# A change to a kernel

A Trainium2 kernel in raw Bass. Each change is traced through the code before it is run; then its result is given, and at the end why.

## The inputs

From the reference program:

~~~python
kernel_name = 'mk_xattn_ffn_d1_seqx_r8_0d5e2b'
~~~

The reference program's inputs, by name, type and shape:

~~~text
x: float32 [4, 256, 256]
ctx_512: float32 [4, 256, 64]
L0_xattn_W_k: float32 [64, 64]
L0_xattn_b_k: float32 [64]
L0_xattn_ln_gamma: float32 [256]
L0_xattn_ln_beta: float32 [256]
L0_ffn_router_w: float32 [32, 256]
L0_ffn_router_b: float32 [32]
L0_ffn_gate_w: float32 [32, 192, 256]
L0_ffn_up_w: float32 [32, 192, 256]
L0_ffn_down_w: float32 [32, 256, 192]
L0_ffn_shared_gate_w: float32 [192, 256]
L0_ffn_shared_up_w: float32 [192, 256]
L0_ffn_shared_down_w: float32 [256, 192]
~~~

## The kernel

This version passes the check below.

~~~python
from contextlib import ExitStack
import concourse.bass as bass
from concourse import mybir
F32 = mybir.dt.float32
BF16 = mybir.dt.bfloat16
I32 = mybir.dt.int32
U32 = mybir.dt.uint32
ALU = mybir.AluOpType
ACT = mybir.ActivationFunctionType
AX = mybir.AxisListType
P = 128
B, S, H = 4, 256, 256
D = 64
NE, TOPK, I = 32, 4, 192
ROUTED_SCALE = 1.8
T = B * S
NT = T // P
TB = S // P
HALF = NT // 2
RSQRT_BITS = 0x5F3759DF
HC = H // P
GU = 2 * I
ROUTES = T * TOPK
PAIRS = NE // 2
HALF_ROWS = 64
SPILL_PAIRS = 15
OFTEN = 4
SPILL_SLOTS = 64
TILES = NE + SPILL_SLOTS // 2
SLOTS = 8
RING = 8
LEAD = 3
GROUP = 4
SHARED = NE
LATE = 20
I0, I1 = 128, 64
LN_EPS, SIM_EPS = 1e-5, 1e-6
SIM_SCALE = float(H) ** -0.5
def build(nc, x, ctxT, wkT, bk, gamma, beta, routerT, router_b, w_gu, w_da, w_db, out):
    es = ExitStack()
    with es:
        def sb(name, shape, dt=F32):
            return es.enter_context(nc.sbuf_tensor(name, shape, dt))
        def pb(name):
            return es.enter_context(nc.psum_tensor(name, [P, 512], F32))
        def sem(name):
            return es.enter_context(nc.semaphore(name))
        rows_d = nc.dram_tensor("rows_d", [T, H], F32, kind="Internal").ap()
        y_d = nc.dram_tensor("y_d", [ROUTES + TILES * P, H], F32, kind="Internal").ap()
        wgu = sb("wgu", [P, (NE + 1) * HC * GU])
        wda = sb("wda", [P, (NE + 1) * H])
        wdb = sb("wdb", [P, PAIRS + 1, H])
        SCRATCH = (NE - LATE) * HC * GU
        at = [0]
        def scratch(parts, words, dt=F32):
            a = wgu[0:parts, LATE * HC * GU + at[0]:LATE * HC * GU + at[0] + words]
            at[0] += words
            assert at[0] <= SCRATCH
            return a if dt == F32 else a.bitcast(dt)
        ctxT_s = scratch(D + 1, T)
        wkT_s = scratch(D + 1, D)
        kvT = scratch(D, T)
        kv = scratch(P, NT * D)
        outT = scratch(D, T)
        gam = scratch(P, S)
        bet = scratch(P, S)
        z1 = scratch(P, 2 * S).rearrange("p (b s) -> p b s", b=2)
        z2 = scratch(P, NT * S).rearrange("p (k s) -> p k s", k=NT)
        logits = scratch(P, NT * NE).rearrange("p (k e) -> p k e", k=NT)
        stats = scratch(P, NT * 6).rearrange("p (k s) -> p k s", k=NT)
        mv_s = scratch(P, NT * 2).rearrange("p (k s) -> p k s", k=NT)
        rs_s = scratch(P, NT)
        newton = scratch(P, 3 * HALF).rearrange("p (v k) -> p v k", v=3)
        at[0] = 0
        NC = NT * TOPK
        oh = scratch(P, NC * NE // 2, BF16)
        prod = scratch(P, NC * NE)
        eqj = scratch(P, NC * TILES // 2, BF16)
        lists = scratch(P, NC * 2 * TILES // 2, BF16)
        eqr = scratch(P, NC * P // 2, BF16)
        cum = scratch(P, (NT + 1) * NE).rearrange("p (k e) -> p k e", k=NT + 1)
        slot = scratch(P, NT * NE).rearrange("p (k e) -> p k e", k=NT)
        slot_a = scratch(P, NT * NE).rearrange("p (k e) -> p k e", k=NT)
        slot_b = scratch(P, NT * NE).rearrange("p (k e) -> p k e", k=NT)
        over_i = scratch(P, NE, I32)
        over_f = scratch(P, NE)
        pre = scratch(P, 2 * (16 + NE)).rearrange("p (b e) -> p b e", b=2)
        jump = scratch(P, NE)
        place = scratch(P, NC)
        place_i = scratch(P, 3 * NC, I32).rearrange("p (v n) -> p v n", v=3)
        place_f = scratch(P, 2 * NC).rearrange("p (v n) -> p v n", v=2)
        idx_pk = scratch(P, 2 * TILES).rearrange("p (v j) -> p v j", v=2)
        idx_a = scratch(P, TILES)
        idx_b = scratch(P, TILES)
        slot_e = scratch(P, SPILL_SLOTS)
        oh4 = oh.rearrange("p (k c e) -> p k c e", k=NT, c=TOPK)
        hits = prod.bitcast(BF16).rearrange("p (s e) -> p s e", s=SPILL_SLOTS)
        prod4 = prod.rearrange("p (k c e) -> p k c e", k=NT, c=TOPK)
        prod3 = prod.rearrange("p (n e) -> p n e", n=NC)
        eqj3 = eqj.rearrange("p (n j) -> p n j", n=NC)
        lists4 = lists.rearrange("p (n v j) -> p n v j", n=NC, v=2)
        eqr3 = eqr.rearrange("p (n r) -> p n r", n=NC)
        xres = sb("xres", [P, NT, H])
        xn = sb("xn", [P, NT, H])
        xnT = sb("xnT", [P, HC, T])
        rt_w = sb("rt_w", [P, HC, NE])
        rt_b = sb("rt_b", [1, NE])
        ones_row = sb("ones_row", [1, P])
        ident = sb("ident", [P, P])
        lower = sb("lower", [P, P], BF16)
        ones = sb("ones", [P, P], BF16)
        iota_f = sb("iota_f", [P, P])
        iota_b = sb("iota_b", [P, P], BF16)
        pcol = sb("pcol", [P, 1])
        dummy = sb("dummy_row", [P, TILES])
        tile_no = sb("tile_no", [P, NT, TOPK], BF16)
        mv = sb("mv", [P, NT, 2])
        rs = sb("rs", [P, NT])
        nmax = sb("nmax", [P, NT])
        esum = sb("esum", [P, NT])
        rsum = sb("rsum", [P, NT])
        top = sb("top", [P, NT, 8])
        topi = sb("topi", [P, NT, 8], U32)
        w4 = sb("w4", [P, NT, TOPK])
        wsum = sb("wsum", [P, NT])
        idxf = sb("idxf", [P, NT, TOPK])
        idx = sb("idx", [P, TILES + 2 * LEAD], I32)
        to = sb("to", [P, TILES], I32)
        from_k = sb("from_k", [P, TILES], I32)
        slot_ei = sb("slot_ei", [P, SPILL_SLOTS], I32)
        spills = sb("spills", [P, 1], I32)
        xg = [xn[:, u, :] for u in range(RING)]
        xgT = sb("xgT", [P, 2, HC, P])
        sg = sb("sg", [P, 2, I])
        h = sb("h", [P, 2 * I])
        hT = sb("hT", [P, 4 * P])
        y = sb("y", [P, 4, H])
        landing = wgu[:, 0:NC * H].rearrange("p (k c h) -> p k c h", k=NT, c=TOPK)
        ps_x = [pb(f"ps_x{n}") for n in range(2)]
        ps_g = [pb(f"ps_g{n}") for n in range(2)]
        ps_h = [pb(f"ps_h{n}") for n in range(2)]
        ps_y = [pb(f"ps_y{n}") for n in range(2)]
        x_in = [sem(f"x_in{n}") for n in range(2)]
        ctx_in, affine_in, router_in = sem("ctx_in"), sem("affine_in"), sem("router_in")
        w_shared = sem("w_shared")
        w_group = [sem(f"w_group{n}") for n in range(LATE // GROUP)]
        w_pair = [sem(f"w_pair{n}") for n in range((NE - LATE) // 2)]
        w_slot = [sem(f"w_slot{n}") for n in range(SLOTS)]
        dve_const, pool_const = sem("dve_const"), sem("pool_const")
        xn_ready = sem("xn_ready")
        xT_done, xT_copied = sem("xT_done"), sem("xT_copied")
        kvT_done, kv_done, kv_copied = sem("kvT_done"), sem("kv_done"), sem("kv_copied")
        oT_done, oT_copied = sem("oT_done"), sem("oT_copied")
        sim_done, sim_read, z_ready, exp_done = sem("sim_done"), sem("sim_read"), sem("z_ready"), sem("exp_done")
        x2_ready, logit_done, logit_copied = sem("x2_ready"), sem("logit_done"), sem("logit_copied")
        top_ready, wexp_done, rows_in = sem("top_ready"), sem("wexp_done"), sem("rows_in")
        oh_ready, rank_done = sem("oh_ready"), sem("rank_done")
        eqj_ready, tile_part, places_ready, idx_done = sem("eqj_ready"), sem("tile_part"), sem("places_ready"), sem("idx_done")
        idx_ready, spill_ready = sem("idx_ready"), sem("spill_ready")
        dve_step, pool_step = sem("dve_step"), sem("pool_step")
        s_gu, s_silu, s_mul, s_hT, s_hTc, s_dn, s_sum = (
            sem(n) for n in ("s_gu", "s_silu", "s_mul", "s_hT", "s_hTc", "s_dn", "s_sum"))
        r_xT, r_xTc, r_gu, r_silu, r_mul, r_hT, r_hTc, r_dn, r_y = (
            sem(n) for n in ("r_xT", "r_xTc", "r_gu", "r_silu", "r_mul", "r_hT", "r_hTc", "r_dn", "r_y"))
        gathered = [sem(f"gathered{n}") for n in range(RING)]
        scattered = [sem(f"scattered{n}") for n in range(4)]
        y_in, final, out_done = [sem(f"y_in{n}") for n in range(NT)], sem("final"), sem("out_done")
        def w_up(e, c):
            return wgu[:, (e * HC + c) * GU:(e * HC + c + 1) * GU]
        def w_up_all(e):
            return wgu[:, e * HC * GU:(e + 1) * HC * GU]
        def w_down0(e):
            return wda[:, e * H:(e + 1) * H]
        def w_down1(e):
            at = e % 2 * I1
            return wdb[at:at + I1, e // 2, :]
        def spill_down1(s, n):
            at = s % 2 * I1
            return wdb[at:at + I1, 2 * (s % SLOTS) + n, :]
        shared_h = [h[:, n * I:(n + 1) * I] for n in range(2)]
        shared_hT0 = [hT[:, 2 * n * P:(2 * n + 1) * P] for n in range(2)]
        shared_hT1 = [hT[0:I1, (2 * n + 1) * P:(2 * n + 2) * P] for n in range(2)]
        h_first = [h[:, 0:I0], h[:, I0:2 * I0]]
        h_rest = [h[:, 2 * I0:2 * I0 + I1], h[:, 2 * I0 + I1:2 * I]]
        hT_first = [hT[:, 0:P], hT[:, P:2 * P]]
        hT_rest = [hT[0:I1, 2 * P:3 * P], hT[I1:2 * I1, 2 * P:3 * P]]
        block = es.enter_context(nc.Block())
        @block.sync
        def _(sp):
            xv = x.rearrange("(k p) h -> p k h", p=P)
            sp.dma_start(xres[:, 0:4, :], xv[:, 0:4, :]).then_inc(x_in[0], 16)
            sp.dma_start(ctxT_s[0:D, :], ctxT).then_inc(ctx_in, 16)
            sp.dma_start(wkT_s[0:D, :], wkT).then_inc(ctx_in, 16)
            sp.dma_start(wkT_s[D:D + 1, :], bk).then_inc(ctx_in, 16)
            sp.dma_start(xres[:, 4:8, :], xv[:, 4:8, :]).then_inc(x_in[1], 16)
            sp.dma_start(gam, gamma.to_broadcast([P, S])).then_inc(affine_in, 16)
            sp.dma_start(bet, beta.to_broadcast([P, S])).then_inc(affine_in, 16)
            sp.dma_start(rt_w[:, :, :], routerT).then_inc(router_in, 16)
            sp.dma_start(rt_b[:, :], router_b).then_inc(router_in, 16)
            by_pair = w_db[:, 0:NE * H].rearrange("i (m t h) -> i m t h", t=2, h=H)
            def load_group(g):
                a, b, done = g * GROUP, (g + 1) * GROUP, w_group[g]
                sp.dma_start(wgu[:, a * HC * GU:b * HC * GU], w_gu[:, a * HC * GU:b * HC * GU]).then_inc(done, 16)
                sp.dma_start(wda[:, a * H:b * H], w_da[:, a * H:b * H]).then_inc(done, 16)
                for t in range(2):
                    sp.dma_start(wdb[t * I1:(t + 1) * I1, a // 2:b // 2, :], by_pair[:, a // 2:b // 2, t, :]).then_inc(done, 16)
            sp.dma_start(w_up_all(SHARED), w_gu[:, SHARED * HC * GU:(SHARED + 1) * HC * GU]).then_inc(w_shared, 16)
            sp.dma_start(w_down0(SHARED), w_da[:, SHARED * H:(SHARED + 1) * H]).then_inc(w_shared, 16)
            sp.dma_start(w_down1(SHARED), w_db[:, SHARED * H:(SHARED + 1) * H]).then_inc(w_shared, 16)
            for g in range(LATE // GROUP):
                load_group(g)
            rv = rows_d.rearrange("(k p) h -> p k h", p=P)
            for n in range(2):
                sp.wait_ge(x2_ready, 4 * n + 4)
                sp.dma_start(rv[:, 4 * n:4 * n + 4, :], xn[:, 4 * n:4 * n + 4, :]).then_inc(rows_in, 16)
            sp.wait_ge(idx_done, 1)
            sp.wait_ge(spill_ready, 1)
            for e in range(LATE, NE):
                sp.wait_ge(r_dn, e - LATE + 1)
                done = w_pair[(e - LATE) // 2]
                sp.dma_start(w_up_all(e), w_gu[:, e * HC * GU:(e + 1) * HC * GU]).then_inc(done, 16)
                sp.dma_start(w_down0(e), w_da[:, e * H:(e + 1) * H]).then_inc(done, 16)
                sp.dma_start(w_down1(e), w_db[:, e * H:(e + 1) * H]).then_inc(done, 16)
            def load_spill(s):
                slot = s % SLOTS
                for n in range(2):
                    sp.wait_ge(r_dn, max(4 * slot + 4, NE - LATE + 2 * s + n + 1) if s < SLOTS else NE + s - SLOTS + 1)
                    e = nc.sync.value_load(slot_ei[0:1, 2 * s + n:2 * s + n + 1], min_val=0, max_val=NE - 1)
                    sp.dma_start(w_up_all(4 * slot + 2 * n), w_gu[:, bass.ds(e * (HC * GU), HC * GU)]).then_inc(w_slot[slot], 16)
                    sp.dma_start(w_down0(4 * slot + 2 * n), w_da[:, bass.ds(e * H, H)]).then_inc(w_slot[slot], 16)
                    sp.dma_start(spill_down1(s, n), w_db[:, bass.ds(e * H, H)]).then_inc(w_slot[slot], 16)
            n_pairs = nc.sync.value_load(spills[0:1, 0:1], min_val=0, max_val=SPILL_PAIRS)
            def spill_loads(first, end):
                for q in range(first, end):
                    with sp.If(n_pairs > q):
                        load_spill(2 * q)
                        load_spill(2 * q + 1)
            spill_loads(0, OFTEN)
            with sp.If(n_pairs > OFTEN):
                spill_loads(OFTEN, SPILL_PAIRS)
            for u in range(4):
                sp.wait_ge(scattered[u], ((n_pairs * 2 + (2 * PAIRS + 3 - u)) >> 2) * 16)
            yv = y_d[0:ROUTES, :].rearrange("(k c p) h -> p k c h", p=P, c=TOPK)
            for k in range(NT):
                sp.dma_start(landing[:, k, :, :], yv[:, k, :, :]).then_inc(y_in[k], 16)
            for u in range(RING):
                sp.wait_ge(gathered[u], ((n_pairs * 2 + (2 * (PAIRS + LEAD) + RING - 1 - u)) >> 3) * 16)
            ov = out.rearrange("(k p) h -> p k h", p=P)
            for q in range(4):
                sp.wait_ge(final, 2 * q + 2)
                sp.dma_start(ov[:, 2 * q:2 * q + 2, :], xres[:, 2 * q:2 * q + 2, :]).then_inc(out_done, 16)
            sp.wait_ge(out_done, 64)
        @block.gpsimd
        def _(pool):
            g = nc.gpsimd
            g.memset(ident[:, :], 0.0).then_inc(pool_step, 1)
            g.memset(lower[:, :], 1.0).then_inc(pool_step, 1)
            g.memset(ones[:, :], 1.0)
            pool.wait_ge(pool_step, 2)
            g.affine_select(out=ident[:, :], in_=ident[:, :], compare_op=ALU.not_equal, fill=1.0,
                            base=0, pattern=[[-1, P]], channel_multiplier=1)
            g.affine_select(out=lower[:, :], in_=lower[:, :], compare_op=ALU.is_gt, fill=0.0,
                            base=0, pattern=[[1, P]], channel_multiplier=-1)
            g.iota(iota_f[:, :], pattern=[[1, P]], base=0, channel_multiplier=0, allow_small_or_imprecise_dtypes=True)
            g.iota(iota_b[:, :], pattern=[[1, P]], base=0, channel_multiplier=0, allow_small_or_imprecise_dtypes=True)
            g.iota(pcol[:, :], pattern=[[0, 1]], base=0, channel_multiplier=1, allow_small_or_imprecise_dtypes=True)
            g.iota(dummy[:, :], pattern=[[P, TILES]], base=ROUTES + P, channel_multiplier=1, allow_small_or_imprecise_dtypes=True)
            g.iota(idx[:, TILES:TILES + 2 * LEAD], pattern=[[0, 2 * LEAD]], base=0, channel_multiplier=1)
            g.iota(tile_no[:, :, :], pattern=[[TOPK, NT], [1, TOPK]], base=1, channel_multiplier=0,
                   allow_small_or_imprecise_dtypes=True).then_inc(pool_const, 1)
            pool.wait_ge(eqj_ready, 1)
            g.tensor_tensor(lists4[:, :, 1, :], eqj3, tile_no[:, :, :].rearrange("p k c -> p (k c)").unsqueeze(2)
                            .to_broadcast([P, NC, TILES]), ALU.mult).then_inc(tile_part, 1)
            def gather(j):
                g.indirect_dma_start(xg[j % RING], None, rows_d, bass.IndirectOffsetOnAxis(ap=idx[:, j:j + 1], axis=0)).then_inc(
                    gathered[j % RING], 16)
            def scatter(j):
                pool.wait_ge(r_y, j + 1)
                g.indirect_dma_start(y_d, bass.IndirectOffsetOnAxis(ap=to[:, j:j + 1], axis=0), y[:, j % 4, :], None).then_inc(
                    scattered[j % 4], 16)
            def pair(m):
                scatter(2 * m)
                scatter(2 * m + 1)
                gather(2 * (m + LEAD))
                gather(2 * (m + LEAD) + 1)
            pool.wait_ge(rows_in, 16 * 2)
            pool.wait_ge(idx_ready, 1)
            for j in range(2 * LEAD):
                gather(j)
            for m in range(PAIRS):
                pair(m)
            pool.wait_ge(spill_ready, 1)
            n_pairs = g.value_load(spills[0:1, 0:1], min_val=0, max_val=SPILL_PAIRS)
            def spill_pairs(first, end):
                for q in range(first, end):
                    with pool.If(n_pairs > q):
                        pair(PAIRS + q)
            spill_pairs(0, OFTEN)
            with pool.If(n_pairs > OFTEN):
                spill_pairs(OFTEN, SPILL_PAIRS)
        @block.scalar
        def _(act):
            a = nc.scalar
            for n in range(2):
                act.wait_ge(kvT_done, n + 1)
                a.activation(kvT[:, n * 512:(n + 1) * 512], ps_h[n][0:D, :], ACT.Copy).then_inc(kv_copied, 1)
            act.wait_ge(kv_done, 1)
            a.activation(kv, ps_y[0][:, :], ACT.Copy).then_inc(kv_copied, 1)
            def copy_xT(n):
                k = n % NT
                act.wait_ge(xT_done, n + 1)
                a.activation(xnT[:, :, k * P:(k + 1) * P], ps_x[n % 2][:, 0:HC * P].rearrange("p (c t) -> p c t", c=HC),
                             ACT.Copy).then_inc(xT_copied, 1)
            def copy_outT(b):
                act.wait_ge(oT_done, b + 1)
                a.activation(outT[:, b * S:(b + 1) * S], ps_y[(b + 1) % 2][0:D, 0:S], ACT.Copy,
                             scale=SIM_SCALE).then_inc(oT_copied, 1)
            for n in range(2):
                for k in range(n * HALF, (n + 1) * HALF):
                    copy_xT(k)
                for b in range(2 * n, 2 * n + 2):
                    copy_outT(b)
            for k in range(NT):
                act.wait_ge(z_ready, k + 1)
                a.activation(z2[:, k, :], z2[:, k, :], ACT.Exp, bias=nmax[:, k:k + 1],
                             accum_out=esum[:, k:k + 1]).then_inc(exp_done, 1)
            for k in range(NT + 1):
                if k < NT:
                    copy_xT(NT + k)
                if k >= 1:
                    act.wait_ge(logit_done, k)
                    a.activation(logits[:, k - 1, :], ps_h[(k - 1) % 2][:, 0:NE], ACT.Copy).then_inc(logit_copied, 1)
            act.wait_ge(top_ready, 1)
            a.activation(w4[:, :, :], w4[:, :, :], ACT.Exp).then_inc(wexp_done, 1)
            for s in range(NT):
                act.wait_ge(s_gu, s + 1)
                if s >= 2:
                    act.wait_ge(s_mul, s - 1)
                a.activation(sg[:, s % 2, :], ps_g[s % 2][:, 0:I], ACT.Silu).then_inc(s_silu, 1)
                act.wait_ge(s_hT, s + 1)
                a.activation(shared_hT0[s % 2], ps_h[s % 2][:, 0:P], ACT.Copy)
                a.activation(shared_hT1[s % 2], ps_h[s % 2][0:I1, P:2 * P], ACT.Copy).then_inc(s_hTc, 1)
            def copy_rows_T(j):
                act.wait_ge(r_xT, j + 1)
                a.activation(xgT[:, j % 2, :, :], ps_x[j % 2][:, 0:HC * P].rearrange("p (c t) -> p c t", c=HC), ACT.Copy).then_inc(r_xTc, 1)
            def silu(j):
                act.wait_ge(r_gu, j + 1)
                if j >= 2:
                    act.wait_ge(r_mul, j - 1)
                a.activation(sg[:, j % 2, :], ps_g[j % 2][:, 0:I], ACT.Silu).then_inc(r_silu, 1)
            def pair(m):
                silu(2 * m)
                silu(2 * m + 1)
                act.wait_ge(r_hT, 2 * m + 1)
                a.activation(hT_first[0], ps_h[0][:, 0:P], ACT.Copy).then_inc(r_hTc, 1)
                copy_rows_T(2 * m + 2)
                act.wait_ge(r_hT, 2 * m + 2)
                a.activation(hT[:, P:3 * P], ps_h[1][:, 0:2 * P], ACT.Copy).then_inc(r_hTc, 1)
                copy_rows_T(2 * m + 3)
            copy_rows_T(0)
            copy_rows_T(1)
            for m in range(PAIRS):
                pair(m)
            act.wait_ge(spill_ready, 1)
            n_pairs = a.value_load(spills[0:1, 0:1], min_val=0, max_val=SPILL_PAIRS)
            def spill_pairs(first, end):
                for q in range(first, end):
                    with act.If(n_pairs > q):
                        pair(PAIRS + q)
            spill_pairs(0, OFTEN)
            with act.If(n_pairs > OFTEN):
                spill_pairs(OFTEN, SPILL_PAIRS)
        @block.tensor
        def _(pe):
            t = nc.tensor
            pe.wait_ge(ctx_in, 48)
            pe.wait_ge(dve_const, 1)
            for n in range(2):
                t.matmul(ps_h[n][0:D, :], wkT_s, ctxT_s[:, n * 512:(n + 1) * 512], start=True, stop=True).then_inc(kvT_done, 1)
            for k in range(NT):
                last = t.matmul(ps_y[0][:, k * D:(k + 1) * D], ctxT_s[:, k * P:(k + 1) * P], wkT_s, start=True, stop=True)
            last.then_inc(kv_done, 1)
            def transpose_x(n):
                k = n % NT
                if n < NT:
                    pe.wait_ge(xn_ready, n + 1)
                else:
                    pe.wait_ge(x2_ready, k + 1)
                if n >= 2:
                    pe.wait_ge(xT_copied, n - 1)
                for c in range(HC):
                    last = t.transpose(ps_x[n % 2][:, c * P:(c + 1) * P], xn[:, k, c * P:(c + 1) * P], ident[:, :])
                last.then_inc(xT_done, 1)
            def attend(b):
                pe.wait_ge(xT_copied, 2 * b + 2)
                pe.wait_ge(kv_copied, 3)
                if b >= 2:
                    pe.wait_ge(oT_copied, b - 1)
                for c in range(TB):
                    k = TB * b + c
                    last = t.matmul(ps_y[(b + 1) % 2][0:D, 0:S], kv[:, k * D:(k + 1) * D], xnT[:, c, b * S:(b + 1) * S],
                                    start=(c == 0), stop=(c == TB - 1))
                last.then_inc(oT_done, 1)
            def sim_bank(k):
                return (ps_g, ps_y)[k // HALF][k % HALF // 2][:, k % 2 * S:(k % 2 + 1) * S]
            def similarity(k):
                b = k // TB
                pe.wait_ge(oT_copied, b + 1 if k < HALF else B)
                t.matmul(sim_bank(k), outT[:, k * P:(k + 1) * P], kvT[:, b * S:(b + 1) * S],
                         start=True, stop=True).then_inc(sim_done, 1)
            def route(k):
                pe.wait_ge(xT_copied, NT + k + 1)
                if k == 0:
                    pe.wait_ge(router_in, 32)
                if k >= 2:
                    pe.wait_ge(logit_copied, k - 1)
                for c in range(HC):
                    t.matmul(ps_h[k % 2][:, 0:NE], xnT[:, c, k * P:(k + 1) * P], rt_w[:, c, :], start=(c == 0), stop=False)
                t.matmul(ps_h[k % 2][:, 0:NE], ones_row[:, :], rt_b[:, :], start=False, stop=True).then_inc(logit_done, 1)
            pe.wait_ge(pool_const, 1)
            for k in range(HALF):
                transpose_x(k)
            for b in range(2):
                attend(b)
                similarity(2 * b)
                similarity(2 * b + 1)
            for k in range(HALF, NT):
                transpose_x(k)
            attend(2)
            attend(3)
            for k in range(HALF, NT):
                similarity(k)
            for k in range(NT + 1):
                if k < NT:
                    transpose_x(NT + k)
                if k >= 1:
                    route(k - 1)
            def shared_up(s):
                if s == 0:
                    pe.wait_ge(sim_read, NT)
                if s >= 2:
                    pe.wait_ge(s_mul, s - 1)
                for c in range(HC):
                    last = t.matmul(ps_g[s % 2][:, 0:GU], xnT[:, c, s * P:(s + 1) * P], w_up(SHARED, c),
                                    start=(c == 0), stop=(c == HC - 1))
                last.then_inc(s_gu, 1)
            def shared_transpose(s):
                pe.wait_ge(s_mul, s + 1)
                pe.wait_ge(logit_copied, NT)
                t.transpose(ps_h[s % 2][:, 0:P], shared_h[s % 2][:, 0:I0], ident[:, :])
                t.transpose(ps_h[s % 2][0:I1, P:2 * P], shared_h[s % 2][:, I0:I], ident[:, :]).then_inc(s_hT, 1)
            def shared_down(s):
                pe.wait_ge(s_hTc, s + 1)
                if s >= 2:
                    pe.wait_ge(s_sum, s - 1)
                t.matmul(ps_y[s % 2][:, 0:H], shared_hT0[s % 2], w_down0(SHARED), start=True, stop=False)
                t.matmul(ps_y[s % 2][:, 0:H], shared_hT1[s % 2], w_down1(SHARED), start=False, stop=True).then_inc(s_dn, 1)
            def rank():
                pe.wait_ge(oh_ready, 1)
                pe.wait_ge(xT_copied, 2 * NT)
                for part, m in enumerate((lower, ones)):
                    for c in range(TOPK):
                        last = t.matmul(ps_x[0][:, part * NT * NE:(part + 1) * NT * NE], m[:, :], oh4[:, :, c, :],
                                        start=(c == 0), stop=(c == TOPK - 1))
                last.then_inc(rank_done, 1)
            def make_lists():
                pe.wait_ge(places_ready, 1)
                pe.wait_ge(tile_part, 1)
                for n in range(NC):
                    last = t.matmul(ps_x[1][:, 0:2 * TILES], eqr3[:, n, :], lists4[:, n, :, :], start=(n == 0), stop=(n == NC - 1))
                last.then_inc(idx_done, 1)
            pe.wait_ge(w_shared, 48)
            for s in range(NT):
                shared_up(s)
                if s >= 1:
                    shared_down(s - 1)
                shared_transpose(s)
                if s == 1:
                    rank()
                if s == 6:
                    make_lists()
            shared_down(NT - 1)
            def rows_T(j):
                pe.wait_ge(gathered[j % RING], 16 * (j // RING + 1))
                if j >= 2:
                    pe.wait_ge(r_xTc, j - 1)
                for c in range(HC):
                    last = t.transpose(ps_x[j % 2][:, c * P:(c + 1) * P], xg[j % RING][:, c * P:(c + 1) * P], ident[:, :])
                last.then_inc(r_xT, 1)
            def up(j):
                pe.wait_ge(r_xTc, j + 1)
                if j >= 2:
                    pe.wait_ge(r_mul, j - 1)
                for c in range(HC):
                    last = t.matmul(ps_g[j % 2][:, 0:GU], xgT[:, j % 2, c, :], w_up(j, c), start=(c == 0), stop=(c == HC - 1))
                last.then_inc(r_gu, 1)
            def spill_up(j):
                s = j - NE
                slot = s % SLOTS
                pe.wait_ge(w_slot[slot], 96 * (s // SLOTS + 1))
                pe.wait_ge(r_xTc, j + 1)
                pe.wait_ge(r_mul, j - 1)
                for c in range(HC):
                    for n in range(2):
                        rows = slice(n * HALF_ROWS, (n + 1) * HALF_ROWS)
                        last = t.matmul(ps_g[j % 2][rows, 0:GU], xgT[:, j % 2, c, rows], w_up(4 * slot + 2 * n, c),
                                        start=(c == 0), stop=(c == HC - 1))
                last.then_inc(r_gu, 1)
            def down(m):
                for n in range(2):
                    j = 2 * m + n
                    pe.wait_ge(r_hTc, j + 1)
                    if m >= 1:
                        pe.wait_ge(r_y, j - 1)
                    t.matmul(ps_y[n][:, 0:H], hT_first[n], w_down0(j), start=True, stop=False)
                for n in range(2):
                    t.matmul(ps_y[n][:, 0:H], hT_rest[n], w_down1(2 * m + n), start=False, stop=True).then_inc(r_dn, 1)
            def spill_down(m):
                for n in range(2):
                    j = 2 * m + n
                    slot = (j - NE) % SLOTS
                    pe.wait_ge(r_hTc, j + 1)
                    pe.wait_ge(r_y, j - 1)
                    for part in range(2):
                        rows = slice(part * HALF_ROWS, (part + 1) * HALF_ROWS)
                        t.matmul(ps_y[n][rows, 0:H], hT_first[n][:, rows], w_down0(4 * slot + 2 * part), start=True, stop=False)
                for n in range(2):
                    for part in range(2):
                        rows = slice(part * HALF_ROWS, (part + 1) * HALF_ROWS)
                        last = t.matmul(ps_y[n][rows, 0:H], hT_rest[n][:, rows], spill_down1(2 * m + n - NE, part), start=False, stop=True)
                    last.then_inc(r_dn, 1)
            def pair(m, spill):
                a, b = 2 * m, 2 * m + 1
                (spill_up if spill else up)(a)
                (spill_up if spill else up)(b)
                pe.wait_ge(r_mul, a + 1)
                t.transpose(ps_h[0][:, 0:P], h_first[0], ident[:, :]).then_inc(r_hT, 1)
                rows_T(a + 2)
                rows_T(b + 2)
                pe.wait_ge(r_mul, b + 1)
                t.transpose(ps_h[1][:, 0:P], h_first[1], ident[:, :])
                t.transpose(ps_h[1][:, P:2 * P], h[:, 2 * I0:2 * I], ident[:, :]).then_inc(r_hT, 1)
                (spill_down if spill else down)(m)
            pe.wait_ge(s_sum, NT)
            rows_T(0)
            rows_T(1)
            for m in range(PAIRS):
                if 2 * m >= LATE:
                    pe.wait_ge(w_pair[m - LATE // 2], 96)
                elif m % 2 == 0:
                    pe.wait_ge(w_group[m // 2], 64)
                pair(m, False)
            pe.wait_ge(spill_ready, 1)
            n_pairs = t.value_load(spills[0:1, 0:1], min_val=0, max_val=SPILL_PAIRS)
            def spill_pairs(first, end):
                for q in range(first, end):
                    with pe.If(n_pairs > q):
                        pair(PAIRS + q, True)
            spill_pairs(0, OFTEN)
            with pe.If(n_pairs > OFTEN):
                spill_pairs(OFTEN, SPILL_PAIRS)
        @block.vector
        def _(dve):
            v = nc.vector
            steps = [0]
            def step_of(ins):
                steps[0] += 1
                ins.then_inc(dve_step, 1)
                return steps[0]
            def link(ins):
                dve.wait_ge(dve_step, step_of(ins))
            v.memset(ctxT_s[D:D + 1, :], 1.0).then_inc(dve_const, 1)
            v.memset(ones_row[:, :], 1.0)
            v.memset(pre[:, :, :], 0.0)
            def rsqrt(where, variance, eps):
                arg, y0, part = newton[:, 0, :], where, newton[:, 1, :]
                link(v.tensor_scalar(arg, variance, eps, None, ALU.add))
                link(v.tensor_scalar(newton[:, 2, :].bitcast(I32), arg.bitcast(I32), 1, None, ALU.arith_shift_right))
                link(v.tensor_scalar(y0.bitcast(I32), newton[:, 2, :].bitcast(I32), -1.0, float(RSQRT_BITS), ALU.mult, ALU.add))
                for n in range(3):
                    link(v.scalar_tensor_tensor(part, y0, -0.5, y0, ALU.mult, ALU.mult))
                    link(v.tensor_tensor(part, part, arg, ALU.mult))
                    last = v.scalar_tensor_tensor(y0, part, 1.5, y0, ALU.add, ALU.mult)
                    if n < 2:
                        link(last)
                return last
            def variances(m, n):
                return m[:, n * HALF:(n + 1) * HALF, 1:2].rearrange("p k o -> p (k o)")
            def normalise(k, done):
                v.tensor_scalar(xn[:, k, :], xres[:, k, :], mv[:, k, 0:1], rs[:, k:k + 1],
                                ALU.subtract, ALU.mult).then_inc(done, 1)
            for n in range(2):
                half = range(n * HALF, (n + 1) * HALF)
                dve.wait_ge(x_in[n], 16)
                for k in half:
                    last = v.bn_stats(stats[:, k, :], xres[:, k, :])
                link(last)
                for k in half:
                    last = v.bn_aggr(mv[:, k, :], stats[:, k, :])
                link(last)
                link(rsqrt(rs[:, n * HALF:(n + 1) * HALF], variances(mv, n), LN_EPS))
                for k in half:
                    normalise(k, xn_ready)
            dve.wait_ge(affine_in, 32)
            for n in range(2):
                half = range(n * HALF, (n + 1) * HALF)
                sim = {k: (ps_g, ps_y)[n][k % HALF // 2][:, k % 2 * S:(k % 2 + 1) * S] for k in half}
                for k in half:
                    dve.wait_ge(sim_done, k // 2 * 2 + 2)
                    last = v.bn_stats(stats[:, k, :], sim[k])
                link(last)
                for k in half:
                    last = v.bn_aggr(mv_s[:, k, :], stats[:, k, :])
                link(last)
                link(rsqrt(rs_s[:, n * HALF:(n + 1) * HALF], variances(mv_s, n), SIM_EPS))
                z2_step = {}
                for k in [*half, None]:
                    if k is not None:
                        if k - 2 in half:
                            dve.wait_ge(dve_step, z2_step[k - 2])
                        v.scalar_tensor_tensor(z1[:, k % 2, :], sim[k], mv_s[:, k, 0:1], gam, ALU.subtract, ALU.mult).then_inc(sim_read, 1)
                    before = (n + 1) * HALF - 1 if k is None else k - 1
                    if before in half:
                        dve.wait_ge(sim_read, before + 1)
                        z2_step[before] = step_of(v.scalar_tensor_tensor(
                            z2[:, before, :], z1[:, before % 2, :], rs_s[:, before:before + 1], bet, ALU.mult, ALU.add))
                    if before - 1 in half:
                        dve.wait_ge(dve_step, z2_step[before - 1])
                        v.tensor_reduce(nmax[:, before - 1:before], z2[:, before - 1, :], AX.X, ALU.max, negate=True).then_inc(z_ready, 1)
                dve.wait_ge(dve_step, z2_step[half[-1]])
                v.tensor_reduce(nmax[:, half[-1]:half[-1] + 1], z2[:, half[-1], :], AX.X, ALU.max, negate=True).then_inc(z_ready, 1)
            for n in range(2):
                half = range(n * HALF, (n + 1) * HALF)
                dve.wait_ge(exp_done, (n + 1) * HALF)
                link(v.reciprocal(rsum[:, half[0]:half[0] + HALF], esum[:, half[0]:half[0] + HALF]))
                dve.wait_ge(xn_ready, (n + 1) * HALF)
                for k in half:
                    last = v.scalar_tensor_tensor(xres[:, k, :], z2[:, k, :], rsum[:, k:k + 1], xres[:, k, :], ALU.mult, ALU.add)
                link(last)
                for k in half:
                    last = v.bn_stats(stats[:, k, :], xres[:, k, :])
                link(last)
                for k in half:
                    last = v.bn_aggr(mv[:, k, :], stats[:, k, :])
                link(last)
                link(rsqrt(rs[:, n * HALF:(n + 1) * HALF], variances(mv, n), LN_EPS))
                for k in half:
                    dve.wait_ge(xT_done, k + 1)
                    normalise(k, x2_ready)
            for k in range(NT):
                dve.wait_ge(logit_copied, k + 1)
                link(v.max(top[:, k, :], logits[:, k, :]))
                last = v.max_index(topi[:, k, :], top[:, k, :], logits[:, k, :])
            link(last)
            v.tensor_tensor(w4[:, :, :], top[:, :, 0:TOPK], top[:, :, 0:1].to_broadcast([P, NT, TOPK]),
                            ALU.subtract).then_inc(top_ready, 1)
            link(v.tensor_copy(idxf[:, :, :], topi[:, :, 0:TOPK]))
            dve.wait_ge(pool_const, 1)
            experts = iota_f[:, 0:NE].unsqueeze(1)
            v.tensor_tensor(oh.rearrange("p (n e) -> p n e", n=NC), experts.to_broadcast([P, NC, NE]),
                            idxf[:, :, :].rearrange("p k c -> p (k c)").unsqueeze(2).to_broadcast([P, NC, NE]),
                            ALU.is_equal).then_inc(oh_ready, 1)
            def shared_product(s):
                dve.wait_ge(s_silu, s + 1)
                v.tensor_tensor(shared_h[s % 2], ps_g[s % 2][:, I:GU], sg[:, s % 2, :], ALU.mult).then_inc(s_mul, 1)
            def shared_sum(s):
                dve.wait_ge(s_dn, s + 1)
                v.tensor_tensor(xres[:, s, :], ps_y[s % 2][:, 0:H], xres[:, s, :], ALU.add).then_inc(s_sum, 1)
            shared_product(0)
            dve.wait_ge(wexp_done, 1)
            link(v.tensor_reduce(wsum[:, :], w4[:, :, :], AX.X, ALU.add))
            link(v.reciprocal(wsum[:, :], wsum[:, :]))
            link(v.scalar_tensor_tensor(w4[:, :, :], w4[:, :, :], ROUTED_SCALE,
                                        wsum[:, :].unsqueeze(2).to_broadcast([P, NT, TOPK]), ALU.mult, ALU.mult))
            shared_product(1)
            shared_sum(0)
            shared_product(2)
            shared_sum(1)
            dve.wait_ge(rank_done, 1)
            ranks = ps_x[0][:, 0:NT * NE].rearrange("p (k e) -> p k e", k=NT)
            totals = ps_x[0][:, NT * NE:2 * NT * NE].rearrange("p (k e) -> p k e", k=NT)
            link(v.memset(cum[:, 0, :], 0.0))
            for k in range(NT):
                link(v.tensor_tensor(cum[:, k + 1, :], cum[:, k, :], totals[:, k, :], ALU.add))
            shared_product(3)
            link(v.tensor_scalar(over_i[:, :], cum[:, NT, :], float(HALF_ROWS - 1 - P), None, ALU.add))
            link(v.tensor_scalar(over_i[:, :], over_i[:, :], 6, None, ALU.arith_shift_right))
            link(v.tensor_scalar(over_f[:, :], over_i[:, :], 0.0, None, ALU.max))
            link(v.tensor_copy(pre[:, 0, 16:], over_f[:, :]))
            for n in range(5):
                a, b = n % 2, 1 - n % 2
                link(v.tensor_tensor(pre[:, b, 16:], pre[:, a, 16:], pre[:, a, 16 - (1 << n):16 + NE - (1 << n)], ALU.add))
            incl = pre[:, 1, 16:]
            shared_sum(2)
            link(v.tensor_tensor(jump[:, :], incl, over_f[:, :], ALU.subtract))
            link(v.scalar_tensor_tensor(jump[:, :], jump[:, :], HALF_ROWS / P, iota_f[:, 0:NE], ALU.mult, ALU.subtract))
            link(v.tensor_scalar(jump[:, :], jump[:, :], float(P), float((NE - 1) * P), ALU.mult, ALU.add))
            link(v.tensor_tensor(slot[:, :, :], ranks, cum[:, 0:NT, :], ALU.add))
            v.scalar_tensor_tensor(slot_a[:, :, :], slot[:, :, :], float(P), jump[:, :].unsqueeze(1).to_broadcast([P, NT, NE]),
                                   ALU.is_ge, ALU.mult)
            link(v.scalar_tensor_tensor(slot_b[:, :, :], experts.to_broadcast([P, NT, NE]), float(P), slot[:, :, :],
                                        ALU.mult, ALU.add))
            link(v.tensor_tensor(slot[:, :, :], slot_a[:, :, :], slot_b[:, :, :], ALU.add))
            shared_product(4)
            link(v.tensor_tensor(prod4, oh4, slot[:, :, :].unsqueeze(2).to_broadcast([P, NT, TOPK, NE]), ALU.mult))
            link(v.tensor_reduce(place[:, :], prod3, AX.X, ALU.add))
            link(v.tensor_copy(place_i[:, 0, :], place[:, :]))
            v.tensor_scalar(place_i[:, 1, :], place_i[:, 0, :], P - 1, None, ALU.bitwise_and)
            link(v.tensor_scalar(place_i[:, 2, :], place_i[:, 0, :], 7, None, ALU.arith_shift_right))
            link(v.tensor_copy(place_f[:, :, :], place_i[:, 1:3, :]))
            v.tensor_tensor(eqj3, iota_b[:, 0:TILES].unsqueeze(1).to_broadcast([P, NC, TILES]),
                            place_f[:, 1, :].unsqueeze(2).to_broadcast([P, NC, TILES]), ALU.is_equal).then_inc(eqj_ready, 1)
            shared_sum(3)
            shared_product(5)
            link(v.tensor_tensor(eqr3, iota_b[:, :].unsqueeze(1).to_broadcast([P, NC, P]),
                                 place_f[:, 0, :].unsqueeze(2).to_broadcast([P, NC, P]), ALU.is_equal))
            dve.wait_ge(eqj_ready, 1)
            v.tensor_scalar(lists4[:, :, 0, :], eqj3, pcol[:, :], None, ALU.mult).then_inc(places_ready, 1)
            shared_sum(4)
            shared_product(6)
            shared_sum(5)
            link(v.tensor_tensor(hits, incl.unsqueeze(1).to_broadcast([P, SPILL_SLOTS, NE]),
                                 iota_f[:, 0:SPILL_SLOTS].unsqueeze(2).to_broadcast([P, SPILL_SLOTS, NE]), ALU.is_le))
            link(v.tensor_reduce(slot_e[:, :], hits, AX.X, ALU.add))
            link(v.tensor_scalar(slot_e[:, :], slot_e[:, :], float(NE - 1), None, ALU.min))
            shared_product(7)
            dve.wait_ge(idx_done, 1)
            link(v.tensor_copy(idx_pk[:, :, :], ps_x[1][:, 0:2 * TILES].rearrange("p (v j) -> p v j", v=2)))
            v.scalar_tensor_tensor(idx_a, idx_pk[:, 1, :], float(P), idx_pk[:, 0, :], ALU.mult, ALU.add)
            link(v.scalar_tensor_tensor(idx_b, idx_pk[:, 1, :], 0.0, dummy[:, :], ALU.is_equal, ALU.mult))
            link(v.scalar_tensor_tensor(to[:, :], idx_a, -float(P), idx_b, ALU.add, ALU.add))
            link(v.tensor_scalar(from_k[:, :], to[:, :], 2, T - P, ALU.arith_shift_right, ALU.bitwise_and))
            v.scalar_tensor_tensor(idx[:, 0:TILES], to[:, :], P - 1, from_k[:, :], ALU.bitwise_and, ALU.bitwise_or).then_inc(idx_ready, 1)
            shared_sum(6)
            v.tensor_copy(slot_ei[:, :], slot_e[:, :])
            link(v.tensor_scalar(spills[:, :], pre[:, 1, 15 + NE:16 + NE], 3.0, None, ALU.add))
            v.tensor_scalar(spills[:, :], spills[:, :], 2, None, ALU.arith_shift_right).then_inc(spill_ready, 1)
            shared_sum(7)
            def product(j):
                dve.wait_ge(r_silu, j + 1)
                n = j % 2
                v.tensor_tensor(h_first[n], ps_g[n][:, I:I + I0], sg[:, n, 0:I0], ALU.mult)
                v.tensor_tensor(h_rest[n], ps_g[n][:, I + I0:GU], sg[:, n, I0:I], ALU.mult).then_inc(r_mul, 1)
            def evict(j):
                dve.wait_ge(r_dn, j + 1)
                if j >= 4:
                    dve.wait_ge(scattered[j % 4], 16 * (j // 4))
                v.tensor_copy(y[:, j % 4, :], ps_y[j % 2][:, 0:H]).then_inc(r_y, 1)
            def pair(m):
                product(2 * m)
                product(2 * m + 1)
                evict(2 * m)
                evict(2 * m + 1)
            for m in range(PAIRS):
                pair(m)
            dve.wait_ge(spill_ready, 1)
            n_pairs = v.value_load(spills[0:1, 0:1], min_val=0, max_val=SPILL_PAIRS)
            def spill_pairs(first, end):
                for q in range(first, end):
                    with dve.If(n_pairs > q):
                        pair(PAIRS + q)
            spill_pairs(0, OFTEN)
            with dve.If(n_pairs > OFTEN):
                spill_pairs(OFTEN, SPILL_PAIRS)
            def add_route(k, c):
                ins = v.scalar_tensor_tensor(xres[:, k, :], landing[:, k, c, :], w4[:, k, c:c + 1], xres[:, k, :], ALU.mult, ALU.add)
                return ins
            added = {}
            for q in range(NT // 2):
                for c in range(TOPK):
                    for k in (2 * q, 2 * q + 1):
                        if c == 0:
                            dve.wait_ge(y_in[k], 16)
                        else:
                            dve.wait_ge(dve_step, added[k])
                        if c < TOPK - 1:
                            added[k] = step_of(add_route(k, c))
                        else:
                            add_route(k, c).then_inc(final, 1)
def kernel(x, ctx_512, L0_xattn_W_k, L0_xattn_b_k, L0_xattn_ln_gamma, L0_xattn_ln_beta, L0_ffn_router_w,
           L0_ffn_router_b, L0_ffn_gate_w, L0_ffn_up_w, L0_ffn_down_w, L0_ffn_shared_gate_w,
           L0_ffn_shared_up_w, L0_ffn_shared_down_w):
    import numpy as np
    from concourse import bacc
    from concourse.bass_utils import run_bass_kernel_spmd
    def all_experts(routed, shared):
        return np.concatenate([np.asarray(routed), np.asarray(shared)[None]], axis=0)
    gate_up = np.concatenate([all_experts(L0_ffn_gate_w, L0_ffn_shared_gate_w),
                              all_experts(L0_ffn_up_w, L0_ffn_shared_up_w)], axis=1)
    down = all_experts(L0_ffn_down_w, L0_ffn_shared_down_w)
    arrays = {
        "x": np.asarray(x).reshape(T, H),
        "ctxT": np.asarray(ctx_512).transpose(2, 0, 1).reshape(D, T),
        "wkT": np.asarray(L0_xattn_W_k).T,
        "bk": np.asarray(L0_xattn_b_k).reshape(1, D),
        "gamma": np.asarray(L0_xattn_ln_gamma).reshape(1, S),
        "beta": np.asarray(L0_xattn_ln_beta).reshape(1, S),
        "routerT": np.asarray(L0_ffn_router_w).T.reshape(HC, P, NE).transpose(1, 0, 2),
        "router_b": np.asarray(L0_ffn_router_b).reshape(1, NE),
        "w_gu": gate_up.reshape(NE + 1, GU, HC, P).transpose(3, 0, 2, 1).reshape(P, -1),
        "w_da": down[:, :, :I0].transpose(2, 0, 1).reshape(I0, -1),
        "w_db": down[:, :, I0:].transpose(2, 0, 1).reshape(I1, -1),
    }
    arrays = {f"in_{n}": np.ascontiguousarray(a) for n, a in arrays.items()}
    nc = bacc.Bacc("TRN2", target_bir_lowering=False, num_devices=1)
    ins = [nc.dram_tensor(n, a.shape, mybir.dt.from_np(a.dtype), kind="ExternalInput").ap() for n, a in arrays.items()]
    out = nc.dram_tensor("out", (T, H), F32, kind="ExternalOutput").ap()
    build(nc, *ins, out)
    r = run_bass_kernel_spmd(nc, [arrays], core_ids=[0])
    return r.results[0]["out"].reshape(B, S, H)
~~~

## The check

Each version is built for the chip and then run in the instruction-level simulator with its race detector on. The run must end, and the outputs must be finite and agree with the reference within bounds. A version can fail by a data race, a semaphore race, a deadlock, NaN or inf, wrong values, a read of memory that it has not written, or a refusal by the build. The simulator fills memory that was never written with NaN and refuses most reads of bytes that still belong to an earlier tile.

## Change 1, to the kernel above

~~~diff
--- before.py
+++ after.py
@@ -25,6 +25,7 @@
 HALF_ROWS = 64
 SPILL_PAIRS = 15
 OFTEN = 4
+ON_PE = (5, 6, 7)
 SPILL_SLOTS = 64
 TILES = NE + SPILL_SLOTS // 2
 SLOTS = 8
@@ -109,6 +110,7 @@
         ident = sb("ident", [P, P])
         lower = sb("lower", [P, P], BF16)
         ones = sb("ones", [P, P], BF16)
+        wide = sb("wide", [P, 512], BF16)
         iota_f = sb("iota_f", [P, P])
         iota_b = sb("iota_b", [P, P], BF16)
         pcol = sb("pcol", [P, 1])
@@ -135,11 +137,13 @@
         h = sb("h", [P, 2 * I])
         hT = sb("hT", [P, 4 * P])
         y = sb("y", [P, 4, H])
+        diagonal = sb("diagonal", [P, len(ON_PE), TOPK, P])
         landing = wgu[:, 0:NC * H].rearrange("p (k c h) -> p k c h", k=NT, c=TOPK)
         ps_x = [pb(f"ps_x{n}") for n in range(2)]
         ps_g = [pb(f"ps_g{n}") for n in range(2)]
         ps_h = [pb(f"ps_h{n}") for n in range(2)]
         ps_y = [pb(f"ps_y{n}") for n in range(2)]
+        sum_bank = [ps_g[1], ps_h[0], ps_h[1]]
         x_in = [sem(f"x_in{n}") for n in range(2)]
         ctx_in, affine_in, router_in = sem("ctx_in"), sem("affine_in"), sem("router_in")
         w_shared = sem("w_shared")
@@ -164,6 +168,7 @@
             sem(n) for n in ("r_xT", "r_xTc", "r_gu", "r_silu", "r_mul", "r_hT", "r_hTc", "r_dn", "r_y"))
         gathered = [sem(f"gathered{n}") for n in range(RING)]
         scattered = [sem(f"scattered{n}") for n in range(4)]
+        diagonals, summed = sem("diagonals"), sem("summed")
         y_in, final, out_done = [sem(f"y_in{n}") for n in range(NT)], sem("final"), sem("out_done")
         def w_up(e, c):
             return wgu[:, (e * HC + c) * GU:(e * HC + c + 1) * GU]
@@ -241,7 +246,7 @@
             for u in range(4):
                 sp.wait_ge(scattered[u], ((n_pairs * 2 + (2 * PAIRS + 3 - u)) >> 2) * 16)
             yv = y_d[0:ROUTES, :].rearrange("(k c p) h -> p k c h", p=P, c=TOPK)
-            for k in range(NT):
+            for k in range(0, NT, 2):
                 sp.dma_start(landing[:, k, :, :], yv[:, k, :, :]).then_inc(y_in[k], 16)
             for u in range(RING):
                 sp.wait_ge(gathered[u], ((n_pairs * 2 + (2 * (PAIRS + LEAD) + RING - 1 - u)) >> 3) * 16)
@@ -256,6 +261,7 @@
             g.memset(ident[:, :], 0.0).then_inc(pool_step, 1)
             g.memset(lower[:, :], 1.0).then_inc(pool_step, 1)
             g.memset(ones[:, :], 1.0)
+            g.memset(wide[:, :], 0.0)
             pool.wait_ge(pool_step, 2)
             g.affine_select(out=ident[:, :], in_=ident[:, :], compare_op=ALU.not_equal, fill=1.0,
                             base=0, pattern=[[-1, P]], channel_multiplier=1)
@@ -370,6 +376,11 @@
             spill_pairs(0, OFTEN)
             with act.If(n_pairs > OFTEN):
                 spill_pairs(OFTEN, SPILL_PAIRS)
+            for u in range(4):
+                act.wait_ge(scattered[u], ((n_pairs * 2 + (2 * PAIRS + 3 - u)) >> 2) * 16)
+            yv = y_d[0:ROUTES, :].rearrange("(k c p) h -> p k c h", p=P, c=TOPK)
+            for k in range(1, NT, 2):
+                a.dma_start(landing[:, k, :, :], yv[:, k, :, :]).then_inc(y_in[k], 16)
         @block.tensor
         def _(pe):
             t = nc.tensor
@@ -559,6 +570,15 @@
             spill_pairs(0, OFTEN)
             with pe.If(n_pairs > OFTEN):
                 spill_pairs(OFTEN, SPILL_PAIRS)
+            for _ in range(44):
+                t.matmul(ps_g[0][:, :], ones[:, :], wide[:, :], start=True, stop=True)
+            pe.wait_ge(diagonals, 1)
+            for n, k in enumerate(ON_PE):
+                pe.wait_ge(y_in[k], 16)
+                for c in range(TOPK):
+                    last = t.matmul(sum_bank[n][:, 0:H], diagonal[:, n, c, :], landing[:, k, c, :],
+                                    start=(c == 0), stop=(c == TOPK - 1))
+                last.then_inc(summed, 1)
         @block.vector
         def _(dve):
             v = nc.vector
@@ -753,6 +773,11 @@
                 evict(2 * m + 1)
             for m in range(PAIRS):
                 pair(m)
+                if 6 <= m < 6 + len(ON_PE):
+                    for c in range(TOPK):
+                        last = v.tensor_scalar(diagonal[:, m - 6, c, :], ident[:, :], w4[:, ON_PE[m - 6], c:c + 1], None, ALU.mult)
+                    if m == 5 + len(ON_PE):
+                        last.then_inc(diagonals, 1)
             dve.wait_ge(spill_ready, 1)
             n_pairs = v.value_load(spills[0:1, 0:1], min_val=0, max_val=SPILL_PAIRS)
             def spill_pairs(first, end):
@@ -766,9 +791,9 @@
                 ins = v.scalar_tensor_tensor(xres[:, k, :], landing[:, k, c, :], w4[:, k, c:c + 1], xres[:, k, :], ALU.mult, ALU.add)
                 return ins
             added = {}
-            for q in range(NT // 2):
+            for pair_of in ((0, 1), (2, 3), (4,)):
                 for c in range(TOPK):
-                    for k in (2 * q, 2 * q + 1):
+                    for k in pair_of:
                         if c == 0:
                             dve.wait_ge(y_in[k], 16)
                         else:
@@ -777,6 +802,9 @@
                             added[k] = step_of(add_route(k, c))
                         else:
                             add_route(k, c).then_inc(final, 1)
+            for n, k in enumerate(ON_PE):
+                dve.wait_ge(summed, n + 1)
+                v.tensor_tensor(xres[:, k, :], sum_bank[n][:, 0:H], xres[:, k, :], ALU.add).then_inc(final, 1)
 def kernel(x, ctx_512, L0_xattn_W_k, L0_xattn_b_k, L0_xattn_ln_gamma, L0_xattn_ln_beta, L0_ffn_router_w,
            L0_ffn_router_b, L0_ffn_gate_w, L0_ffn_up_w, L0_ffn_down_w, L0_ffn_shared_gate_w,
            L0_ffn_shared_up_w, L0_ffn_shared_down_w):
~~~

### Trace

1. Hunks in order.
- `ON_PE = (5, 6, 7)`: three token blocks.
- `wide` is [P, 512] BF16, 1024 bytes per partition.
- `diagonal` is [P, 3, 4, 128] F32, 6144 bytes. `sum_bank` aliases `ps_g[1]`, `ps_h[0]`, `ps_h[1]`.
- New semaphores `diagonals` and `summed`.
- The sync loop now loads `landing` for k = 0, 2, 4, 6 only.
- Pool adds a memset of `wide`.
- Scalar adds waits on `scattered[0..3]`, then loads k = 1, 3, 5, 7.
- Tensor adds 44 matmuls into `ps_g[0]`, a wait on `diagonals`, then 3 groups of 4 matmuls.
- Vector adds 12 `tensor_scalar` at m = 6, 7, 8, shrinks the route loop to blocks 0..4, and adds three PSUM additions into `xres`.

2. Space. `wgu` is 33·768·4 = 101376 bytes, `wda` 33792, `wdb` 17408, and `xres`, `xn`, `xnT` 24576 together. That makes 177152. The constants and small tables add about 4.9 KB, and `xgT`, `sg`, `h`, `hT`, `y` add 11264, for about 193.3 KB. With 7168 more it is about 200.4 thousand bytes against about 212,800. More than 5 KiB remains. No PSUM tensor is added.

3. Is `wide` written before PE reads it? Pool issues the memset ahead of `pool.wait_ge(pool_step, 2)`, and the last iota carries `.then_inc(pool_const, 1)`. PE executed `pe.wait_ge(pool_const, 1)` long before the new loop. The memset has no increment of its own. Each Q7 core takes its instructions in order, and the iota completes only when all eight cores are done, so its increment covers the memset. `pool_step` still receives exactly two increments.

4. Are the 44 matmuls legal? `ones` is BF16 [128, 128], `wide` BF16 [128, 512], and the output is 512 fp32 = 2048 bytes, one whole bank. Each has `start=True`, and nothing reads the result afterwards. The open question is the earlier readers of `ps_g[0]`: `silu(a)` on ACT and `product(a)` on DVE. In the last pair PE waits `pe.wait_ge(r_mul, b + 1)`. DVE's product waits `r_silu` first, so both readers have finished. With n_pairs = 0 the last pair is m = 15, b = 31, and r_mul ≥ 32 is waited. With n_pairs = 15 it is m = 30, with 62. Both cases are ordered.

5. The sum banks. `ps_g[1]` is covered by the same r_mul wait at b + 1. `ps_h[0]` and `ps_h[1]` were last read by ACT's `hT_first[0]` copy and its `hT[:, P:3 * P]` copy. `down` or `spill_down` waits `r_hTc >= j + 1` for both j of the pair, which covers them before PE's tail. Could another engine touch these banks during the tail? DVE may still be in `evict`, reading `ps_y[0]` and `ps_y[1]`, which are different banks. ACT has no `activation` after its last pair. No bank is shared at the same time.

6. Accumulation groups. For n = 0, k = 5: c = 0 has start=True, c = 3 has stop=True, all on `ps_g[1][:, 0:256]`. n = 1 uses `ps_h[0]`, n = 2 `ps_h[1]`. One group is open per bank, so no first matmul clears another group's bits. When DVE reads `ps_g[1]` after `summed` ≥ 1, PE may be writing `ps_h[0]`, another bank. MATMULs complete in program order, so the Trainium skill's PSUM page supports attaching the increment to the last matmul of each group.

7. Is `diagonal` complete and right? At m = 6, 7, 8 the index m - 6 is 0, 1, 2 and the block is 5, 6, 7. `m == 5 + len(ON_PE)` gives 8, so the final `last` (c = 3, third block) increments `diagonals` once. DVE is a strict FIFO, so the eleven earlier writes precede it. The inputs are `ident`, ordered by DVE's `pool_const` wait, and `w4`, whose normalisation was under `link`. The value is diag[p, i] = w4[p, k, c] for p = i, else 0. Hence lhsT.T @ rhs gives w4[i] · landing[i, :], the same term `add_route` computed. Both operands are fp32 with K = 128, M = 128, N = 256.

8. ACT's DMA into `landing`. The region is words 0..8191 of `wgu`, that is, experts 0 to 10 in part, also used by spill slots. What orders PE's last weight reads before this write? ACT waits `scattered[u]` for every u at the full total: for n_pairs = 0, (32 + 3 - u) >> 2 = 8 for each u, times 16 = 128. For n_pairs = 1, it is (34 + 3 - u) >> 2 = 9, 9, 8, 8. These are exactly the counts of tiles j with j % 4 = u. Each scatter follows r_y, which follows r_dn, which follows all of PE's up and down matmuls of that tile. SP's spill writes were waited by PE through `w_slot` (96 per round), so they too are behind. In DRAM, `y_d` is fully landed, since only the full count satisfies these waits.

9. Are partial increments a hazard here? The total equals the sum of all increments on each `scattered[u]`, so no later DMA can fill the count. SP and ACT both only wait, and nobody clears. ACT's `n_pairs` is its own `value_load`, taken after `spill_ready`, in scope at the tail and not rewritten. A DMA from ACT is allowed.

10. Semaphores of landing. y_in[0, 2, 4, 6] come from SP and y_in[1, 3, 5, 7] from ACT, each 16 once. DVE waits blocks 0..4, PE waits 5, 6, 7. No wait is left without a producer. ACT reaches its tail after its last pair and needs only Pool, DVE and PE progress in pairs, none of which depends on the tails. PE's tail needs `diagonals`, incremented at m = 8. No cycle.

11. DVE tail. Pairs (0, 1) and (2, 3) behave as before. For (4,): c = 0 waits y_in[4]; c = 1 to 3 each wait `dve_step` at added[4]; then `final` is 5. The additions for 5, 6, 7 raise it to 6, 7, 8. SP waits 2, 4, 6, 8 and stores blocks 0–1, 2–3, 4–5, 6–7. Increments come from one FIFO engine in block order, so each store sees its blocks.

12. Is `xres[:, 5..7, :]` settled before the new `tensor_tensor`? The last writer is `shared_sum`, which increments s_sum. PE waited `s_sum` at NT before routed work, and DVE later waited r_dn, giving order. The instruction has one PSUM input and one SBUF input and an SBUF output, which VectorE allows.

13. Weighing: every new write and read has an ordering line, values match apart from rounding of a reordered sum, and space holds. The riskiest new access is ACT's write into `landing` over weights PE reads; it is closed by `act.wait_ge(scattered[u], ((n_pairs * 2 + (2 * PAIRS + 3 - u)) >> 2) * 16)`. Next is the reuse of `ps_g` and `ps_h`, closed by the last pair's r_mul and r_hTc waits. The forecast is that this version passes.

Verdict before the run: it passes the check (chance of passing: 91 in 100).

### Result

The version passed the check. It also gave the right result on a Trainium2 chip.

## Why change 1 passed

A near version failed with a data race:

~~~text
PsumBankConflict: PSUM bank conflict (core 0): PE WRITE(ps_x1) and the earlier Activation READ(ps_x1) both use PSUM bank 1, partitions 0-31, and nothing orders them: the earlier instruction is Activation instruction #186 and engine PE is only synchronized with Activation instructions through #185.
Prior Instruction I-2549 : ACT Activation wait:S[r_xT]>=42 out=[dt.float32@xgT_set+256:[[512, 128], [1, 256]]] in=[dt.float32@ps_x1_set:[[512, 128], [1, 256]], 0, 1, 0] func=ActivationFunctionType.Copy  update:S[r_xTc]++1
[cut]
~~~

From that version to this one:

~~~diff
--- before.py
+++ after.py
@@ -144,4 +144,5 @@
         ps_h = [pb(f"ps_h{n}") for n in range(2)]
         ps_y = [pb(f"ps_y{n}") for n in range(2)]
+        sum_bank = [ps_g[1], ps_h[0], ps_h[1]]
         x_in = [sem(f"x_in{n}") for n in range(2)]
         ctx_in, affine_in, router_in = sem("ctx_in"), sem("affine_in"), sem("router_in")
@@ -576,5 +577,5 @@
                 pe.wait_ge(y_in[k], 16)
                 for c in range(TOPK):
-                    last = t.matmul(ps_x[n][:, 0:H] if n < 2 else ps_h[0][:, 0:H], diagonal[:, n, c, :], landing[:, k, c, :],
+                    last = t.matmul(sum_bank[n][:, 0:H], diagonal[:, n, c, :], landing[:, k, c, :],
                                     start=(c == 0), stop=(c == TOPK - 1))
                 last.then_inc(summed, 1)
@@ -804,5 +805,5 @@
             for n, k in enumerate(ON_PE):
                 dve.wait_ge(summed, n + 1)
-                v.tensor_tensor(xres[:, k, :], (ps_x[n] if n < 2 else ps_h[0])[:, 0:H], xres[:, k, :], ALU.add).then_inc(final, 1)
+                v.tensor_tensor(xres[:, k, :], sum_bank[n][:, 0:H], xres[:, k, :], ALU.add).then_inc(final, 1)
 def kernel(x, ctx_512, L0_xattn_W_k, L0_xattn_b_k, L0_xattn_ln_gamma, L0_xattn_ln_beta, L0_ffn_router_w,
            L0_ffn_router_b, L0_ffn_gate_w, L0_ffn_up_w, L0_ffn_down_w, L0_ffn_shared_gate_w,
~~~

The easiest place to break is the choice of PSUM banks for PE's tail. In each pair ACT ends with the copy `a.activation(hT[:, P:3 * P], ...)`, which raises `r_hTc`, and then `copy_rows_T(2 * m + 3)`, which reads `ps_x[1]`. PE's last wait on ACT inside a pair is `pe.wait_ge(r_hTc, j + 1)`, which covers the first but not the second.

The near version used `ps_x[n]` for n < 2. Its message shows the ACT read of `ps_x1` at `S[r_xT]>=42`, so j = 41 = 2·19 + 3. This fits the last pair, m = 19, when `n_pairs` is 4 (likely). PE was synchronized only through #185, and the read is #186. The later `y_in[5]` DMA issued by ACT does not show that this activation completed.

`sum_bank = [ps_g[1], ps_h[0], ps_h[1]]` avoids that bank. The last reads of `ps_g[1]` precede `pe.wait_ge(r_mul, b + 1)`, and those of `ps_h[0]` and `ps_h[1]` precede the `r_hTc` waits. The `r_mul` wait also frees `ps_g[0]` for the 44 matmuls.

The deciding rule, that two engines on one bank and quadrant need an order, comes from the message and the skill's PSUM page. On a chip the near version could raise `PSUM_COLLISION`, not run.

The trace in hindsight. Steps 4 and 5 decided it: they tie `ps_g` to `r_mul` at b + 1 and both `ps_h` banks to `r_hTc`. The SBUF sum (about 200.6 thousand bytes), the `scattered` counts (8 each for no spill pairs; 9, 9, 8, 8 for one) and the `final` count of 8 hold on recount. The trace ranked ACT's `landing` load as the riskiest access and the bank reuse second; the near version shows the bank choice was the sharper edge. It did not note that ACT's last copy of `ps_x[1]` has no wait behind it on PE, which the chosen banks make harmless. The result settles for the tested inputs that the build accepts the kernel and that the reordered sum stays within bounds. Other spill counts were traced only, not run.

To carry over. When new tail matmuls reuse PSUM banks after a pipelined loop, find each bank's last reader on every engine in the final trip and check that a wait on the writing engine covers that very instruction, not one just before it.
